# A change to a kernel

A Trainium2 kernel in raw Bass. Each change is traced through the code before it is run; then its result is given, and at the end why.

## The inputs

From the reference program:

~~~python
kernel_name = 'mk_cond_seq_d4_seqx_r4_e9a80c'
~~~

The reference program's inputs, by name, type and shape:

~~~text
x: float32 [4, 512, 288]
cond_1152: float32 [4, 288]
L0_cond_w_adaln: float32 [288, 1728]
L0_cond_b_adaln: float32 [1728]
L0_cond_w_qkv: float32 [288, 864]
L0_cond_b_qkv: float32 [864]
L0_cond_w_proj: float32 [288, 288]
L0_cond_b_proj: float32 [288]
L0_cond_w_gate: float32 [288, 4]
L0_cond_w1: float32 [4, 288, 1152]
L0_cond_b1: float32 [4, 1152]
L0_cond_w2: float32 [4, 1152, 288]
L0_cond_b2: float32 [4, 288]
L1_cond_W_qkv: float32 [288, 864]
L1_cond_b_qkv: float32 [864]
L1_cond_W_proj: float32 [288, 288]
L1_cond_b_proj: float32 [288]
L1_cond_W_fc1: float32 [288, 1152]
L1_cond_b_fc1: float32 [1152]
L1_cond_W_fc2: float32 [1152, 288]
L1_cond_b_fc2: float32 [288]
L1_cond_W_ada: float32 [288, 1728]
L1_cond_b_ada: float32 [1728]
L2_cond_P: float32 [288, 64]
L2_cond_W: float32 [2016, 288]
L2_cond_b: float32 [2016]
L3_cond_ln1_w: float32 [288]
L3_cond_ln1_b: float32 [288]
L3_cond_wq: float32 [288, 288]
L3_cond_wk: float32 [288, 288]
L3_cond_wv: float32 [288, 288]
L3_cond_wo: float32 [288, 288]
L3_cond_wo_b: float32 [288]
L3_cond_ln2_w: float32 [288]
L3_cond_ln2_b: float32 [288]
L3_cond_fc1_w: float32 [288, 1152]
L3_cond_fc1_b: float32 [1152]
L3_cond_fc2_w: float32 [1152, 288]
L3_cond_fc2_b: float32 [288]
L3_cond_ada_w: float32 [288, 1728]
L3_cond_ada_b: float32 [1728]
~~~

## The kernel

This version passes the check below. Parts that the changes do not touch are left out, as marked.

~~~python
from contextlib import ExitStack
import numpy as np
import concourse.bass as bass
from concourse import mybir
ALU = mybir.AluOpType
ACT = mybir.ActivationFunctionType
AX = mybir.AxisListType
F32 = mybir.dt.float32
F32R = mybir.dt.float32r
I32 = mybir.dt.int32
B, N, C = 4, 512, 288
NH = 16
HD = C // NH
HID = 4 * C
NE = 4
RD = 64
P = 128
TT = N // P
KC = 3
CW = C // KC
REP = 4
CR = C - 2 * P
NJ = HID // P
NQ = 3
NJP = NJ // NQ
AHEAD = 3
HG = 4
NG = NH // HG
HT = P // HD
QT = -(-2 * NH // HT)
QR = [HD * min(HT, 2 * NH - HT * i) for i in range(QT)]
NU = TT * HG
# ... lines 33 to 44 left out
FWD_AT = B * NG * len(FWD_KT)
assert FWD_AT + NE * B * len(FWD_J) == RD and B * NG * TT == RD
RSQRT_MAGIC = 0x5F3759DF
def other_work(g, kt, place, prev, nxt, l):
# ... lines 49 to 64 left out
    for kind, arg in work.get((kt, place), []):
        if kind == "P" and g and not nxt:
            continue
        if kind == "R" and g + arg >= NG and not nxt:
            continue
        if kind in ("on", "rb", "ob") and g == 0 and not prev:
            continue
        if kind[:3] in ("T1", "LN1") and not nxt:
            continue
        if kind[:3] in ("pj", "T2", "LN2", "lg", "lt", "top") and not prev:
# ... lines 75 to 83 left out
        for kt in range(TT):
# ... lines 85 to 90 left out
def banks_of_other_work():
    table = {}
    n = 0
    for g in range(NG):
        for kt in range(TT):
            for place in "ABC":
                for kind, arg in other_work(g, kt, place, True, True, 0):
                    if kind[:2] in ("LN", "to", "rb", "HH"):
# ... lines 99 to 101 left out
                for l in range(2):
                    for kind, arg in other_work(g, kt, place, True, True, l):
                        if kind == "HH":
                            table["HH%d" % l, arg] = 6 + (n - 1) % 2
# ... lines 106 to 113 stand in the diff
def kernel_body(nc, a, out):
    modd = nc.dram_tensor("mod_rows", [NL, B, MOD], F32).ap()
    qkd = nc.dram_tensor("qk_rows", [2 * NH, 2, HD, N], F32).ap()
    vd = nc.dram_tensor("skew_rows", [B, RD * RD], F32).ap()
    with ExitStack() as ctx:
        base = [nc.sbuf_base + 31 & ~31]
        def put(name, shape, dt, at):
            size = 4 * int(np.prod(shape[1:]))
            assert at + size <= nc.sbuf_usable_end, (name, at + size)
            return nc.alloc_sbuf_tensor_at(name, shape, dt, offset=at), at + (size + 31 & ~31)
        def keep(name, shape, dt=F32):
            t, base[0] = put(name, shape, dt, base[0])
# ... lines 126 to 128 left out
        h2T = keep("h2T", [P, KC, B * N])
        wqh = keep("wqh", [P, 2, 3 * C], F32R)
        wqraw, _ = put("wqraw", [P, KC, 3 * C], F32, base[0])
# ... lines 132 to 139 left out
        onesr = keep("onesr", [2, CR], F32R)
# ... lines 141 to 143 left out
        lgT, _ = put("lgT", [NE, N], F32, base[0])
        xn = keep("xn", [P, TT, KC * P])
        hTh = keep("hTh", [P, KC, N], F32R)
        wqt, _ = put("wqt", [P, 3 * C], F32R, base[0])
        hTraw, _ = put("hTraw", [P, KC, N], F32, base[0])
        hTl = keep("hTl", [P, KC, N], F32R)
# ... lines 150 to 152 left out
        qk = keep("qk", [P, 2, 2, N], F32R)
        vaug = keep("vaug", [P, TT, NH, 32])
        mx = keep("mx", [P, NG, TT, HG])
        nm = keep("nm", [P, NG, TT, 2 * HG], F32R)
        oc = keep("oc", [P, N])
# ... lines 158 to 160 left out
        nmT = keep("nmT", [2 * HG, N], F32R)
# ... lines 162 to 171 left out
        hC = keep("hC", [CW, RD])
        hS = keep("hS", [CW, RD])
        hs = keep("hs", [CW, 8])
        hmask = keep("hmask", [CW, RD])
# ... lines 176 to 201 stand in the diff
        EUt, at = put("EUt", [RD, B, C], F32, at)
        zT, zat = put("zT", [RD, N], F32, region)
        xT, _ = put("xT", [CW, KC, N], F32, zat)
# ... lines 205 to 211 stand in the diff
        skew, at = put("skew", [RD, B, RD], F32, at)
        sx, at = put("sx", [RD, 2, B, RD], F32, at)
        ey, at = put("ey", [RD, 2, 2, B, RD], F32, at)
        eye8, at = put("eye8", [RD, 2, B, RD], F32, at)
        assert at <= nc.sbuf_usable_end
        ps = ctx.enter_context(nc.psum_tensor("ps", [P, 8, N], F32))
        def bank(i):
            return ps[:, i, :]
# ... lines 220 to 226 stand in the diff
            ld_wp0 ld_wp1 ld_wp2 ld_b2 hi_w w1_ready w2_ready hh_done hs_done
            fc1_mm gf_done gh_done gl_done fc2_mm evac_done gm_done xm_done
            hh_init hh_step hh_ready hh_mm hh_cp hh_up u_tr u_cp eu_mm eu_cp xc_done xt_tr xt_cp z_mm z_cp r_mm xr_done
            out_done setup_done sp_passed pool_passed dve_passed pe_passed""".split()
        S = {n: ctx.enter_context(nc.semaphore(n)) for n in names}
        block = ctx.enter_context(nc.Block())
        @block.sync
        def _(sp):
            for dst, src in ((ident[:, :], a["ident"]), (cols[:, :, :], a["cols"]),
                             (lowmask[:, :, :, :], a["lowmask"]),
                             (wgate[:, :, :], a["w_gate"].rearrange("c p e -> p c e")), (masks[:, :], a["masks"]),
                             (onesr[:, :].bitcast(F32), a["ones"]), (selden[:, :], a["selden"]), (eye8[:, :, :, :], a["eye8"])):
                sp.dma_start(dst, src).then_inc(S["ld_const"], 16)
            sp.dma_start(silu[0:CW, :, :], a["condT"].rearrange("(c p) b -> p c b", p=CW)).then_inc(S["ld_cond"], 16)
            def load_wf(k):
                src = a["w_skew"][:, k * 1024:(k + 1) * 1024]
                sp.dma_start(wf[0:CW, k % 2, 0:2, :], src[0:2 * CW].rearrange("(c p) n -> p c n", p=CW)).then_inc(S[f"ld_wf{k % 2}"], 16)
                sp.dma_start(wf[:, k % 2, 2, :], src[2 * CW:C + 1]).then_inc(S[f"ld_wf{k % 2}"], 16)
            def load_ada(l):
                src = a["w_ada"][l]
                sp.dma_start(ada[0:CW, l % 2, 0:2, :], src[0:2 * CW].rearrange("(c p) n -> p c n", p=CW)).then_inc(S[f"ld_ada{l % 2}"], 16)
                sp.dma_start(ada[:, l % 2, 2, :], src[2 * CW:C + 1]).then_inc(S[f"ld_ada{l % 2}"], 16)
# ... lines 249 to 265 left out
            for l in range(NL):
# ... lines 267 to 269 left out
                if l == 0:
                    sp.wait_ge(S["mod_mm"], 4 * NL)
                else:
                    sp.wait_ge(S["fc2_mm"], NJ * B * (NE + l - 1) + 3)
# ... lines 274 to 310 stand in the diff
                        stack(b + (B * l + (g > 0)), (g + 3) % NG)
                        if g != 1:
                            maxima(b * NG + (G0 + g + 1), (g + 1) % NG)
                for g in range(NG - 1):
# ... lines 315 to 317 left out
                def load_piece(p, k):
                    sp.dma_start(w1raw[:, :, NJP * P * k:NJP * P * (k + 1)],
                                 a["w1"][p][:, :, NJP * P * k:NJP * P * (k + 1)].rearrange("c p n -> p c n")).then_inc(S[f"ld_wp{k}"], 16)
                    sp.dma_start(w2raw[:, NJP * k:NJP * (k + 1), :],
                                 a["w2"][p][NJP * P * k:NJP * P * (k + 1)].rearrange("(j p) n -> p j n", p=P)).then_inc(S[f"ld_wp{k}"], 16)
                def load_bias(p):
                    sp.dma_start(b2b[:, p % 2, :], a["b2"][p].partition_broadcast(P)).then_inc(S["ld_b2"], 16)
                p = 0 if l == 0 else NE + l - 1
                sp.wait_ge(S["st_mm"], NU * (NG * B * (l + 1) - 1))
# ... lines 327 to 334 left out
                for p in range(1, NE if l == 0 else 0):
                    for k in range(NQ):
                        sp.wait_ge(S["fc1_mm"], NJ * (B * p - 1) + NJP * (k + 1))
                        sp.wait_ge(S["fc2_mm"], NJ * (B * p - 1) + NJP * (k + 1) + 3)
# ... lines 339 to 342 left out
            with sp.Fori(0, B) as b:
# ... lines 344 to 348 left out
        def _(pool):
# ... lines 350 to 379 left out
            for j in range(RD):
# ... lines 381 to 392 left out
                if j + 1 < RD:
                    row, rest = hr[:, j + 1:RD], hA[:, :, j + 1:RD]
# ... lines 395 to 409 left out
        def _(pe):
            mm, tr = nc.tensor.matmul, nc.tensor.transpose
            pe.sem_inc(S["tr2_done"], 2 * KC)
            pe.sem_inc(S["pv_done"], 16)
            pe.sem_inc(S["fc2_mm"], 3)
            pe.wait_ge(S["silu_done"], 2)
            for n in range(8):
# ... lines 417 to 420 left out
                for c in range(KC):
                    k = CW + (c == KC - 1)
                    ins = mm(ps[0:B, n % 4, :], silu[0:k, c, :], wf[0:k, (n // 2) % 2, c, (n % 2) * 512:(n % 2) * 512 + 512],
# ... lines 424 to 427 left out
            for l in range(NL):
# ... lines 429 to 431 left out
                for n in range(4):
                    for c in range(KC):
                        k = CW + (c == KC - 1)
                        ins = mm(ps[0:B, 4 + n, 0:MC], silu[0:k, c, :], ada[0:k, l % 2, c, n * MC:(n + 1) * MC],
# ... lines 436 to 452 left out
            def pair_products(to, left, right):
                for h in range(2):
                    for b in range(B):
                        q = (h * B + b) * RD
                        ins = mm(ps[0:RD, to, q:q + RD], left[:, 1 - h, b, :], right[:, h, b, :], start=True, stop=True)
# ... lines 458 to 463 left out
                e = (TAYLOR - 1 + n) % 2
                pair_products(2 + e, ey[:, e], ey[:, e])
            def products(c, wh, wl, h_high, h_low):
# ... lines 467 to 475 stand in the diff
                        pe.wait_ge(S[reads[n][0]], reads[n][1])
                    reads[n] = (sem, value)
                    return n
                def qk_tile(i, tile):
                    n = bank_free("P", tile, "lo_done", i * QT + (tile + 1))
                    rows, o = QR[tile], HT * HD * tile
                    for c in range(KC):
                        if tile == 0:
                            pe.wait_ge(S["h1_ready"], i * KC + (c + 1))
                        for k, (w, h) in enumerate(products(c, wqh, wql, hTh, hTl)):
                            ins = mm(ps[0:rows, n, :], w[:, c, o:o + rows], h[:, c, :], start=(c == 0 and k == 0), stop=(c == KC - 1))
                    ins.then_inc(S["qk_mm"], 1)
                def v_tile(t):
                    n = bank_free("V", t, "v_ready", it * TT + (t + 1))
                    for c in range(KC):
                        for k, (w, h) in enumerate(products(c, wqh, wql, hTh, hTl)):
                            ins = mm(ps[:, n, 0:C], h[:, c, t * P:(t + 1) * P], w[:, c, 2 * C:3 * C], start=(c == 0 and k == 0), stop=(c == KC - 1))
                    ins.then_inc(S["v_mm"], 1)
                def turn_maxima(g):
                    n = bank_free("R", g % NG, "nmT_ready", G + (g + 1))
                    pe.wait_ge(S["nm_ready"], G + (g + 1))
                    for qt in range(TT):
                        ins = tr(ps[0:2 * HG, n, qt * P:(qt + 1) * P], nm[:, g % NG, qt, :].bitcast(F32), ident[:, :])
                    ins.then_inc(S["nm_tr"], 1)
                def row_sums(g):
                    n = bank_free("on", g % NG, "rec_done", G + (g + 1))
                    pe.wait_ge(S["oc_done"], G + (g + 2))
                    for qt in range(TT):
                        ins = mm(ps[:, n, qt * HG:(qt + 1) * HG], oc[:, qt * P:(qt + 1) * P], selden[:, :], start=True, stop=True)
                    ins.then_inc(S["on_mm"], 1)
                def turn_reciprocals(g):
                    n = bank_free("ob", g % NG, "oT_ready", G + (g + 2))
                    pe.wait_ge(S["rbc_ready"], G + (g + 1))
                    for qt in range(TT):
                        ins = tr(ps[:, n, qt * P:(qt + 1) * P], rbc[:, qt, :, :].rearrange("p h r -> p (h r)"), ident[:, :])
                    ins.then_inc(S["ob_tr"], 1)
                def turn_layernorm(which, c, i):
                    ready, done, read = (("xn1_ready", "tr1_done", "h1r_done"), ("xn2_ready", "tr2_done", "h2_ready"))[which - 1]
# ... lines 514 to 520 left out
                    ins.then_inc(S[done], 1)
                def projection(t, i):
# ... lines 523 to 525 left out
                    for g in range(NG):
                        ins = mm(ps[:, n, 0:C], oT[:, g, t * P:(t + 1) * P], wproj[:, g, :], start=(g == 0), stop=(g == NG - 1))
                    ins.then_inc(S["pj_mm"], 1)
                def gate_logits(i, bb):
                    n = bank_free("lg", 0, "lg_cp", i + 1)
                    pe.wait_ge(S["h2_ready"], i * KC + KC)
                    for c in range(KC):
                        ins = mm(ps[0:NE, n, :], wgate[:, c, :], h2T[:, c, bass.ds(bb * N, N)], start=(c == 0), stop=(c == KC - 1))
# ... lines 534 to 540 left out
                def reflect(s):
                    done = b * (FWD_AT // B) + s if l == 0 else b * (RD // B) + (RD + s)
                    n = bank_free(f"HH{l}", s, "hh_cp", done + 1)
                    wait_alone(pe, S["hh_ready"], done + 1, S["pe_passed"])
# ... lines 545 to 567 stand in the diff
                    if kt == 0:
                        pe.wait_ge(S["oc_done"], G + (g + 1))
                    if g == 0:
                        pe.wait_ge(S["v_ready"], it * TT + (kt + 1))
                    for i in range(HG):
                        ins = mm(ps[32 * i:32 * i + 32, 4, :], vaug[:, kt, g % NG * HG + i, :], pT[:, kt % 2 * HG + i, :],
                                 start=(kt == 0), stop=(kt == TT - 1), tile_position=(0, 32 * i))
                    ins.then_inc(S["pv_done"], 1)
                def tiles(g, kt, which):
                    for i in which:
                        score_tiles(g, kt, (i,))
                        if g + 2 < NG or nxt:
                            max_tiles(g + 2, kt, (i,), 2 * NU)
                def others(g, kt, place):
                    for kind, arg in other_work(g, kt, place, prev, nxt, l):
# ... lines 583 to 604 left out
                def pv(g, kt):
                    if kt:
                        value_products(g, kt - 1)
                    elif g or prev:
                        value_products(g - 1, TT - 1)
                def all_read():
                    for sem, value in reads.values():
                        pe.wait_ge(S[sem], value)
                def start():
# ... lines 614 to 621 left out
                    pe.wait_ge(S["wq_ready"], l + 1)
                    for tile in range(QT - 1):
# ... lines 624 to 626 left out
                    for g in range(2):
                        for qt in range(TT):
                            max_tiles(g, qt, range(HG), 0)
                            if l == 0 and TT * g + qt < DOUBLINGS - KC - QT + 1:
                                double(KC + QT - 1 + TT * g + qt)
                    turn_maxima(0)
# ... lines 633 to 639 stand in the diff
                    turn_reciprocals(NG - 1)
                    for t in range(TT):
                        projection(t, it)
                    p = 0 if l == 0 else NE + l - 1
# ... lines 644 to 650 left out
                    all_read()
                return start, steps, end
            def fc1(p, first, it, j):
                if first and j % NJP == 0:
                    pe.wait_ge(S["w1_ready"], NQ * p + j // NJP + 1)
                pe.wait_ge(S["gh_done"], it * NJ + (j + 1))
                o = j * P
                for c in range(KC):
                    if j == 0:
                        pe.wait_ge(S["hs_done"], it * KC + (c + 1))
                    for n, (w, h) in enumerate(products(c, w1h, w1l, hh, hl)):
                        ins = mm(bank(j % 3), w[:, c, o:o + P], h[:, c, :], start=(c == 0 and n == 0), stop=(c == KC - 1))
                ins.then_inc(S["fc1_mm"], 1)
            def fc2(p, first, it, j):
                if first and j % NJP == 0:
                    pe.wait_ge(S["w2_ready"], NQ * p + j // NJP + 1)
                pe.wait_ge(S["gl_done"], it * NJ + (j + 4))
                for t in range(TT):
                    if j == 0:
                        pe.wait_ge(S["evac_done"], it * TT + (t + 1))
                    for n, (g, w) in enumerate(((gh, w2h), (gh, w2l), (gl, w2h))):
                        ins = mm(ps[:, 4 + t, 0:C], g[:, j % 3, t * P:(t + 1) * P], w[:, j, :], start=(j == 0 and n == 0),
                                 stop=(j == NJ - 1 and n == 2))
                ins.then_inc(S["fc2_mm"], 1)
            def mlp(p, b, first, prev, done, moe):
                it = b + B * p
                for j in range(NJ):
                    if j >= done:
                        fc1(p, first, it, j)
                    if j == 1 and prev:
                        fc2(p - first, False, it - 1, NJ - 1)
                    if j >= 2:
                        fc2(p, first, it, j - 2)
# ... lines 684 to 687 left out
                fc2(p, first, it, NJ - 2)
            def rotation_matrices():
# ... lines 690 to 694 left out
                for b in range(B):
                    ins = mm(ps[0:RD, 4 + b, 0:C], GE[:, b, :], hU[:, :], start=True, stop=True)
                ins.then_inc(S["eu_mm"], 1)
                pe.wait_ge(S["eu_cp"], 1)
            def rotation():
                pe.wait_ge(S["evac_done"], TT * B * (NE + 1) + TT)
                for b in range(B):
# ... lines 702 to 711 left out
                    for c in range(KC):
                        pe.wait_ge(S["xt_cp"], b * KC + (c + 1))
                        ins = mm(ps[0:RD, 3, :], U[:, c, :], xT[:, c, :], start=(c == 0), stop=(c == KC - 1))
                    ins.then_inc(S["z_mm"], 1)
                    pe.wait_ge(S["z_cp"], b + 1)
                    for t in range(TT):
                        if b:
                            pe.wait_ge(S["xr_done"], (b - 1) * TT + t + 1)
                        ins = mm(ps[:, 4 + t, 0:C], zT[:, t * P:(t + 1) * P], EUt[:, b, :], start=True, stop=True)
                        ins.then_inc(S["r_mm"], 1)
            for l in range(NL):
# ... lines 723 to 734 stand in the diff
                    p = e if l == 0 else NE + l - 1
                    mlp(p, 0, True, e > 0, 0 if e else AHEAD, l == 0)
                    with pe.Fori(1, B) as b:
                        mlp(p, b, False, True, 0, l == 0)
                fc2(p, False, B * p + B - 1, NJ - 1)
        @block.scalar
        def _(act):
# ... lines 742 to 755 left out
            def qkv_weights_high(l):
                act.wait_ge(S["ld_w"], 48 * (l + 1))
                A(wqh[:, :, :], wqraw[:, 0:2, :], ACT.Copy).then_inc(S["wq_hi"], 1)
                A(wqt[:, :], wqraw[:, 2, :], ACT.Copy).then_inc(S["wq_hi"], 1)
            for l in range(NL):
# ... lines 761 to 769 left out
                A(modx[:, :, :].rearrange("b s (r c) -> b s r c", c=CR), modsb[:, :].rearrange("b (s c) -> b s c", c=C)[:, :, 2 * P:C].unsqueeze(2)
                  .to_broadcast([B, 6, REP, CR]), ACT.Copy).then_inc(S["mod_rep"], 1)
                act.dma_start(modd[l], modsb[:, :]).then_inc(S["mod_stored"], 16)
            def hidden_tile(l, e, it, j):
                act.wait_ge(S["fc1_mm"], it * NJ + (j + 1))
                act.wait_ge(S["gl_done"], it * NJ + (j + 1))
                act.wait_ge(S["fc2_mm"], it * NJ + (j + 1))
                gelu, bias = ACT.Gelu if l == 2 else ACT.Gelu_apprx_tanh, cols[:, l, COL_FC + NJ * e + j:COL_FC + NJ * e + j + 1]
                A(gf[:, j % 3, :], bank(j % 3), gelu, bias=bias).then_inc(S["gf_done"], 1)
                A(gh[:, j % 3, :], bank(j % 3), gelu, bias=bias).then_inc(S["gh_done"], 1)
            def products_out(n, done, cols=2 * RD):
                act.wait_ge(S["hh_mm"], done + 1)
                A(hR[:, 0:cols], ps[0:CW, n, 0:cols], ACT.Copy).then_inc(S["hh_cp"], 1)
            def weights_high(p, k):
                act.wait_ge(S[f"ld_wp{k}"], 32 * (p + 1))
                o = slice(NJP * P * k, NJP * P * (k + 1))
                if NQ * p + k:
                    act.wait_ge(S["w1_ready"], NQ * p + k)
                A(w1h[:, :, o], w1raw[:, 0:2, o], ACT.Copy).then_inc(S["hi_w"], 1)
                A(w1t[:, :], w1raw[:, 2, o], ACT.Copy).then_inc(S["hi_w"], 1)
                A(w2h[:, NJP * k:NJP * (k + 1), :], w2raw[:, NJP * k:NJP * (k + 1), :], ACT.Copy).then_inc(S["hi_w"], 1)
            def attention_work(l, b, prev, nxt):
# ... lines 792 to 805 stand in the diff
                    if which == 1:
                        act.wait_ge(S["v_mm"], i * TT) if not (isinstance(i, int) and i == 0) else None
                        dst = hTraw[:, c, :]
                    else:
                        dst = h2T[:, c, bass.ds(bb * N, N)]
                    A(dst, ps[:, BANK[f"T{which}", c], :], ACT.Identity, bias=modcol[:, l, 2 * which - 2, c, bass.ds(bb, 1)],
                      scale=modcol[:, l, 2 * which - 1, c, bass.ds(bb, 1)]).then_inc(S[("h1r_done", "h2_ready")[which - 1]], 1)
                def split_high(c, i):
                    act.wait_ge(S["h1r_done"], i * KC + (c + 1))
                    A(hTh[:, c, :], hTraw[:, c, :], ACT.Copy).then_inc(S["h1h_done"], 1)
                def spread_reciprocals(g):
                    act.wait_ge(S["rec_done"], G + (g + 1))
                    A(rbc[:, :, :, :], rsm[:, :, :].unsqueeze(3).to_broadcast([P, TT, HG, 32]), ACT.Copy).then_inc(S["rbc_ready"], 1)
                def sums_out(g):
                    act.wait_ge(S["pv_done"], G * TT + (TT * (g + 1) + 16))
                    act.wait_ge(S["oT_ready"], G + (g + 1))
                    A(oc[:, :], bank(4), ACT.Copy).then_inc(S["oc_done"], 1)
                def exps(g, kt, which):
                    if not nxt and g == NG - 1 and kt == TT - 1 and which[0] == 0:
                        weights_high(0 if l == 0 else NE + l - 1, 0)
                    for i in which:
                        act.wait_ge(S["st_mm"], G * NU + (NU * g + kt * HG + i + 1))
                        act.wait_ge(S["pv_done"], G * TT + (TT * g + kt + 15))
                        A(pT[:, kt % 2 * HG + i, :], bank(2 + i % 2), ACT.Exp, scale=SCALE).then_inc(S["exp_done"], 1)
# ... lines 830 to 835 left out
                def reflect_out(s):
                    done = b * (FWD_AT // B) + s if l == 0 else b * (RD // B) + (RD + s)
                    products_out(BANK[f"HH{l}", s], done, (2 - l) * RD)
                def others(g, kt, place):
                    for kind, arg in other_work(g, kt, place, prev, nxt, l):
# ... lines 841 to 857 left out
                def pv(g, kt):
                    if kt == 0 and (g or prev):
                        sums_out(g - 1)
                def start():
# ... lines 862 to 864 left out
                    for tile in range(QT - 1):
# ... lines 866 to 880 left out
            def mlp(l, e, p, b, first, last, done=0):
                it = b + B * p
                for j in range(NJ):
                    for k in weights_at(j, first, last):
                        weights_high(p + (k == 0), k)
                    if j >= done:
# ... lines 887 to 889 left out
            for l in range(NL):
# ... lines 891 to 900 left out
                        A(zT[:, :], ps[0:RD, 3, :], ACT.Copy).then_inc(S["z_cp"], 1)
                act.wait_ge(S["md_step"], 18 * (l + 1))
                act.wait_ge(S["wq_ready"], l + 1)
                attention_work(l, 0, False, True)[0]()
# ... lines 905 to 911 stand in the diff
                if l == 1:
                    act.wait_ge(S["u_tr"], 1)
                    A(hU[:, :], ps[0:RD, 3, 0:C], ACT.Copy).then_inc(S["u_cp"], 1)
                    act.wait_ge(S["eu_mm"], 1)
                    A(EUt[:, :, :], ps[0:RD, 4:8, 0:C], ACT.Copy).then_inc(S["eu_cp"], 1)
                passes = NE if l == 0 else 1
                for e in range(passes):
                    p = e if l == 0 else NE + l - 1
                    mlp(l, e, p, 0, True, False, 0 if e else AHEAD)
                    with act.Fori(1, B - 1) as b:
# ... lines 922 to 926 left out
        def _(dve):
# ... lines 928 to 934 left out
            def layernorm(which, i, b, eps, parts, xn_free=None):
# ... lines 936 to 943 left out
                for part in parts:
                    if part in "ab":
                        for t in (0, 1) if part == "a" else (2, 3):
                            step(V.bn_stats(stats[:, t, :], xrow(b, t)), t == TT - 1)
                    if part == "c":
# ... lines 949 to 953 left out
                    if part in "def":
# ... lines 955 to 957 left out
                    if part == "g":
                        assert k[0] == LN_STEPS, k
                        if xn_free:
                            dve.wait_ge(*xn_free)
                    if part in "gh":
                        for t in (0, 1) if part == "g" else (2, 3):
                            V.tensor_scalar(xn[:, t, 0:C], xrow(b, t), mv[:, t, 0:1], y[:, t:t + 1],
                                            ALU.subtract, ALU.mult).then_inc(S[f"xn{which}_ready"], 1)
                    if part == "h":
                        dve.wait_ge(S[f"xn{which}_ready"], i * TT + TT)
                        V.tensor_copy(xn[:, :, C:KC * P].rearrange("p t (r c) -> p t r c", c=CR),
                                      xn[:, :, 2 * P:C].unsqueeze(2).to_broadcast([P, TT, REP - 1, CR])).then_inc(S[f"xc{which}_ready"], 1)
# ... lines 970 to 986 left out
            def qkv_weights_low(l):
                dve.wait_ge(S["wq_hi"], 2 * (l + 1))
                V.tensor_tensor(wql[:, 0:2, :], wqraw[:, 0:2, :], wqh[:, :, :].bitcast(F32), ALU.subtract)
                V.scalar_tensor_tensor(out=wql[:, 2, :], in0=wqt[:, :].bitcast(F32), scalar=masks[:, 1:2], in1=wqraw[:, 2, :],
                                       op0=ALU.mult, op1=ALU.add).then_inc(S["wq_ready"], 1)
# ... lines 992 to 1023 left out
            def hidden_low(it, j):
                dve.wait_ge(S["gh_done"], it * NJ + (j + 4))
                V.tensor_tensor(gl[:, j % 3, :], gf[:, j % 3, :], gh[:, j % 3, :].bitcast(F32), ALU.subtract).then_inc(S["gl_done"], 1)
            def split_input(i, b):
                if not (isinstance(i, int) and i == 0):
                    dve.wait_ge(S["fc1_mm"], i * NJ)
                for c in range(KC):
                    V.tensor_copy(hh[:, c, :], h2T[:, c, bass.ds(b * N, N)]).then_inc(S["hh_done"], 1)
                for c in range(KC):
                    dve.wait_ge(S["hh_done"], i * KC + (c + 1))
                    src = h2T[:, c, bass.ds(b * N, N)]
                    if c < 2:
                        V.tensor_tensor(hl[:, c, :], src, hh[:, c, :].bitcast(F32), ALU.subtract).then_inc(S["hs_done"], 1)
                    else:
                        V.scalar_tensor_tensor(out=hl[:, c, :], in0=hh[:, c, :].bitcast(F32), scalar=masks[:, 0:1], in1=src,
                                               op0=ALU.mult, op1=ALU.add).then_inc(S["hs_done"], 1)
            def weights_low(p, k):
                o, q = slice(NJP * P * k, NJP * P * (k + 1)), slice(NJP * k, NJP * (k + 1))
# ... lines 1042 to 1044 left out
                V.scalar_tensor_tensor(out=w1l[:, 2, o], in0=w1t[:, :].bitcast(F32), scalar=masks[:, 1:2], in1=w1raw[:, 2, o],
                                       op0=ALU.mult, op1=ALU.add).then_inc(S["w1_ready"], 1)
                dve.wait_ge(S["hi_w"], n + 3)
                V.tensor_tensor(w2l[:, q, :], w2raw[:, q, :], w2h[:, q, :].bitcast(F32), ALU.subtract).then_inc(S["w2_ready"], 1)
            def attention_work(l, b, prev, nxt):
                G, it = b * NG + B * NG * l, b + B * l
                def low_part(i, tile):
                    dve.wait_ge(S["hi_done"], i * QT + (tile + 1))
                    rows, slot = QR[tile], tile % 2
                    V.scalar_tensor_tensor(out=qk[0:rows, slot, 1, :], in0=ps[0:rows, BANK["P", tile], :], scalar=cols[0:rows, l, tile:tile + 1],
                                           in1=qk[0:rows, slot, 0, :].bitcast(F32), op0=ALU.add, op1=ALU.subtract).then_inc(S["lo_done"], 1)
                def split_h1(i, c):
                    dve.wait_ge(S["h1h_done"], i * KC + (c + 1))
                    if c < 2:
                        V.tensor_tensor(hTl[:, c, :], hTraw[:, c, :], hTh[:, c, :].bitcast(F32), ALU.subtract).then_inc(S["h1_ready"], 1)
# ... lines 1060 to 1069 stand in the diff
                    dve.wait_ge(S["nh_done"], G + (g + 1))
                    V.scalar_tensor_tensor(out=nm[:, g % NG, :, HG:2 * HG], in0=mx[:, g % NG, :, :], scalar=-1.0,
                                           in1=nm[:, g % NG, :, 0:HG].bitcast(F32), op0=ALU.mult, op1=ALU.subtract).then_inc(S["nm_ready"], 1)
                def v_out(t):
                    dve.wait_ge(S["v_mm"], it * TT + (t + 1))
                    dve.wait_ge(S["pv_done"], it * 16 + 16)
                    V.tensor_tensor(vaug[:, t, :, 0:HD], ps[:, BANK["V", t], 0:C].rearrange("p (h d) -> p h d", h=NH),
                                    vbias[:, :].rearrange("p (h d) -> p h d", h=NH), ALU.add).then_inc(S["v_ready"], 1)
                def reciprocals(g):
                    dve.wait_ge(S["on_mm"], G + (g + 1))
                    V.reciprocal(rsm[:, :, :].rearrange("p t h -> p (t h)"), ps[:, BANK["on", g % NG], 0:NU]).then_inc(S["rec_done"], 1)
                def normalise(g):
                    dve.wait_ge(S["ob_tr"], G + (g + 1))
# ... lines 1083 to 1089 left out
                def tiles(g, kt, which):
                    if not nxt and g == NG - 1 and kt == TT - 1 and which[0] == 0:
                        weights_low(0 if l == 0 else NE + l - 1, 0)
                    if g + 2 < NG or nxt:
                        maxima(g + 2, kt, which, 2 * NU)
                        if kt == TT - 1 and which[-1] == HG - 1:
                            negate(g + 2)
                def others(g, kt, place):
                    for kind, arg in other_work(g, kt, place, prev, nxt, l):
# ... lines 1099 to 1112 left out
                        elif kind[:3] == "LN2":
                            layernorm(2, it - 1, b - 1, EPS[l], kind[3], (S["tr1_done"], it * KC + (2 * KC if nxt else KC)))
# ... lines 1115 to 1135 left out
                def end():
                    reciprocals(NG - 1)
                    normalise(NG - 1)
                    dve.wait_ge(S["st_mm"], NU * NG * B * (l + 1))
# ... lines 1140 to 1149 left out
            def top2(b, lt_bank):
# ... lines 1151 to 1161 left out
                V.tensor_tensor(e1, lg, tkm[:, 0, :].unsqueeze(2).to_broadcast([P, TT, NE]), ALU.subtract).then_inc(S["tk_in"], 1)
# ... lines 1163 to 1172 left out
                step(V.tensor_reduce(tkm[:, 1, :], sel, AX.X, ALU.add))
                V.reciprocal(tkm[:, 0, :], tkm[:, 1, :]).then_inc(S["tk_r"], 1)
                dve.wait_ge(S["tk_r"], b + 1)
                V.tensor_tensor(cw[:, bass.ds(b * TT, TT), :], sel, tkm[:, 0, :].unsqueeze(2).to_broadcast([P, TT, NE]),
                                ALU.mult).then_inc(S["cw_ready"], 1)
                assert k[0] == 9, k
            def bias_out(p, i):
                dve.wait_ge(S["fc2_mm"], i * NJ + (NJ + 3))
                if not (isinstance(i, int) and i == 0):
                    dve.wait_ge(S["xm_done"], i * TT)
                for t in range(TT):
                    V.tensor_tensor(tmp[:, t, :], ps[:, 4 + t, 0:C], b2b[:, p % 2, :], ALU.add).then_inc(S["evac_done"], 1)
            def add_mlp(l, e, i, b, t):
                dve.wait_ge(S["evac_done"], i * TT + (TT + t + 1))
                src = tmp[:, t, :]
                if l == 0:
                    V.scalar_tensor_tensor(out=src, in0=src, scalar=cw[:, bass.ds(b * TT + t, 1), e:e + 1].rearrange("p a n -> p (a n)"),
                                           in1=gate_row(b), op0=ALU.mult, op1=ALU.mult).then_inc(S["gm_done"], 1)
                else:
                    V.tensor_tensor(src, src, gate_row(b), ALU.mult).then_inc(S["gm_done"], 1)
                dve.wait_ge(S["gm_done"], i * TT + (t + 1))
                V.tensor_tensor(xrow(b, t), xrow(b, t), src, ALU.add).then_inc(S["xm_done"], 1)
            def mlp(l, e, p, b, prev, next_batch, first, last, ahead=False, done=0):
                it = b + B * p
                for j in range(NJ):
                    for k in weights_at(j, first, last):
                        weights_low(p + (k == 0), k)
                    if j == NJ - 1 and next_batch is not None:
# ... lines 1201 to 1205 left out
                    if j >= done:
                        hidden_low(it, j)
                    if prev is not None:
                        if j == 1:
                            bias_out(prev[0], it - 1)
                        if 2 <= j < 2 + TT:
                            add_mlp(l, prev[1], it - 1, prev[2], j - 2)
            dve.wait_ge(S["mod_stored"], 16 * NL)
            for l in range(NL):
# ... lines 1215 to 1219 left out
                        if b < 2:
                            dve.wait_ge(S["xr_done"], TT)
                            layernorm(1, B * l, 0, EPS[l], ("abcd", "efgh")[b])
                dve.wait_ge(S["ld_gate"], 32 * l + 16)
# ... lines 1224 to 1230 stand in the diff
                dve.wait_ge(S["ld_gate"], 32 * l + 32)
                dve.wait_ge(S["h2_ready"], KC * B * (l + 1))
                passes = NE if l == 0 else 1
                for e in range(passes):
# ... lines 1235 to 1237 left out
                    with dve.Fori(1, B - 1) as b:
# ... lines 1239 to 1246 left out
def kernel(**inputs):
# ... lines 1248 to 1251 left out
    def split_heads(w, bias):
        o = np.zeros((NH, 32, C), f)
        o[:, :HD] = w.reshape(NH, HD, C)
        o[0, HD] = bias
        return o.reshape(NG, P, C)
    def chunks(w, times):
        o = np.zeros((KC, P, w.shape[1]), f)
        o[0:2] = w[:2 * P].reshape(2, P, -1)
        for i in range(times):
            o[2, CR * i:CR * (i + 1)] = w[2 * P:]
        return o
    def by_group(w):
        qk = w[:, :2 * C].reshape(-1, 2, NG, HG * HD).transpose(0, 2, 1, 3).reshape(-1, 2 * C)
        return np.concatenate([qk, w[:, 2 * C:]], 1)
# ... lines 1266 to 1275 left out
    for l in range(NL):
        for i in range(QT):
            cols[:QR[i], l, i] = by_group(qkv_b[l][None])[0, HT * HD * i:HT * HD * i + QR[i]]
        for i, v in enumerate(ln[l]):
            cols[:, l, COL_LN + KC * i:COL_LN + KC * (i + 1)] = chunks(v[:, None], REP)[:, :, 0].T
        for e, v in enumerate(fc1_b[l]):
            cols[:, l, COL_FC + NJ * e:COL_FC + NJ * (e + 1)] = v.reshape(NJ, P).T
# ... lines 1283 to 1312 left out
~~~

## The check

Each version is built for the chip and then run in the instruction-level simulator with its race detector on. The run must end, and the outputs must be finite and agree with the reference within bounds. A version can fail by a data race, a semaphore race, a deadlock, NaN or inf, wrong values, a read of memory that it has not written, or a refusal by the build. The simulator fills memory that was never written with NaN and refuses most reads of bytes that still belong to an earlier tile.

## Change 1, to the kernel above

~~~diff
--- before.py
+++ after.py
@@ -106,8 +106,15 @@
     return table
 BANK = banks_of_other_work()
 MAX_BANKS = (0, 1, 5)
+HALF = P // 2
+NPAIR = NH // 2
+KMAX = 3 * HD
+KROW = KMAX + 2
+HEAD = (1, 0, 3, 2)
 def weights_at(j, first, last):
     return [k for k, at, when in ((0, 6, last), (1, 0, first), (2, 4, first)) if when and j == at]
+def stored(i, tile):
+    return 32 * (i * ((QT + 1) // 2 if tile % 2 == 0 else QT // 2) + tile // 2 + 1)
 def wait_alone(eng, sem, value, passed):
     eng.wait_ge(sem, value)
     eng.sem_inc(passed, 1)
@@ -176,26 +183,29 @@
         hones = keep("hones", [CW, CW])
         hr = keep("hr", [CW, 2 * RD])
         region = base[0]
-        qs, at = put("qs", [P, NH, N], F32R, region)
-        ks, at = put("ks", [P, NH, N], F32R, at)
+        qs, at = put("qs", [P, 2, NPAIR, N], F32R, region)
+        ks, at = put("ks", [P, 2, NPAIR, N], F32R, at)
         oT, at = put("oT", [P, NG, N], F32, at)
         pT, at = put("pT", [P, 2 * HG, N], F32, at)
         shared = at
+        last_q = region + 2 * NH * N * 4 - NPAIR * N * 4 - 2 * N * 4
+        last_k = region + 2 * NH * N * 4 - 2 * N * 4
         w1h, at = put("w1h", [P, 2, HID], F32R, region)
         w1l, at2 = put("w1l", [P, KC, HID], F32R, at)
         w1raw, at = put("w1raw", [P, KC, HID], F32, at)
-        w1t, at = put("w1t", [P, NJP * P], F32R, at)
-        hh, at = put("hh", [P, KC, N], F32R, at)
-        assert region + 3 * HG * N * 4 <= at <= region + NH * N * 4
-        w2h, at = put("w2h", [P, NJ, C], F32R, region + NH * N * 4)
+        w2h, at = put("w2h", [P, NJ, C], F32R, at)
         w2l, at2 = put("w2l", [P, NJ, C], F32R, at)
         w2raw, at = put("w2raw", [P, NJ, C], F32, at)
-        assert at <= region + (NH + 3 * HG) * N * 4
+        assert at <= last_q
+        hh, at = put("hh", [P, KC, N], F32R, at)
         hl, at = put("hl", [P, KC, N], F32R, at)
+        b2b, at = put("b2b", [P, 2, C], F32, at)
+        assert at >= last_q + 2 * N * 4
+        w1t, at = put("w1t", [P, NJP * P], F32R, at)
+        assert at <= last_k
         gf, at = put("gf", [P, 3, N], F32, at)
         gh, at = put("gh", [P, 3, N], F32R, at)
         gl, at = put("gl", [P, 3, N], F32R, at)
-        b2b, at = put("b2b", [P, 2, C], F32, at)
         hU, _ = put("hU", [RD, C], F32, at)
         tmp, at = put("tmp", [P, TT, C], F32, at)
         assert at <= shared
@@ -205,7 +215,7 @@
         assert at <= shared
         ada, at = put("ada", [CW + 1, 2, KC, MOD], F32, region)
         wf, at = put("wf", [CW + 1, 2, KC, 1024], F32, at)
-        assert at >= region + 2 * NH * N * 4
+        assert at >= last_k + 2 * N * 4
         vsb, at = put("vsb", [B, 2, 512], F32, at)
         modsb, at = put("modsb", [B, MOD], F32, at)
         modx, at = put("modx", [B, 6, P], F32, at)
@@ -220,7 +230,7 @@
         names = """ld_const ld_x ld_cond ld_wf0 ld_wf1 ld_ada0 ld_ada1 ld_skew ld_gate ld_w ld_p silu_done
             skew_mm skew_out skew_stored0 skew_stored1 sk_tr sk_dve ex_mm ex_ev mod_mm mod_cp mod_rep mod_stored mod_tr md_step
             ln1_step ln2_step xn1_ready xn2_ready xc1_ready xc2_ready tr1_done tr2_done h1_ready h2_ready
-            h1r_done h1h_done wq_hi wq_ready qk_mm hi_done lo_done qk_st stack_ld0 stack_ld1 stack_ld2 stack_ld3 ones_ld
+            h1r_done h1h_done wq_hi wq_ready qk_mm hi_done lo_done qk_st0 qk_st1 stack_ld0 stack_ld1 stack_ld2 stack_ld3 ones_ld
             v_mm v_ready max_mm mx_done nh_done nm_ready nm_tr nmT_ready nm_ld0 nm_ld1 st_mm exp_done pv_done
             oc_done on_mm rec_done rbc_ready ob_tr oT_ready pj_mm xa_g xa_done
             lg_mm lg_cp lg_tr tk_step tk_in tk_exp tk_r cw_ready
@@ -274,37 +284,44 @@
                 if l:
                     sp.wait_ge(S["xm_done"], TT * B * (NE + l - 1))
                 sp.dma_start(gates[:, :, :], modd[l, :, 2 * C:3 * C].partition_broadcast(P)).then_inc(S["ld_gate"], 16)
-                sp.dma_start(ks[4 * HD:4 * HD + 2, :, :].rearrange("r h (t n) -> r (h t) n", n=CR).bitcast(F32),
-                             onesr[:, :].bitcast(F32).unsqueeze(1).to_broadcast([2, NH * N // CR, CR])).then_inc(S["ones_ld"], 16)
+                for e in range(2):
+                    sp.dma_start(ks[HALF * e + KMAX:HALF * e + KROW, :, :, :].rearrange("r a h (t n) -> r (a h t) n", n=CR).bitcast(F32),
+                                 onesr[:, :].bitcast(F32).unsqueeze(1).to_broadcast([2, NH * N // CR, CR])).then_inc(S["ones_ld"], 16)
                 def store_tile(i, tile):
                     o = HT * tile
-                    if not (isinstance(i, int) and i == 0):
+                    if i:
                         for g in range(o // (2 * HG), (o + QR[tile] // HD - 1) // (2 * HG) + 1):
-                            wait_alone(sp, S[f"stack_ld{g}"], i * 80, S["sp_passed"])
+                            sp.wait_ge(S[f"stack_ld{g}"], i * 128)
                     for part, done in enumerate(("hi_done", "lo_done")):
-                        wait_alone(sp, S[done], i * QT + (tile + 1), S["sp_passed"])
-                        sp.dma_start(qkd[o:o + QR[tile] // HD, part], qk[0:QR[tile], tile % 2, part, :].bitcast(F32)).then_inc(S["qk_st"], 16)
-                    wait_alone(sp, S["qk_st"], i * 32 * QT + 32 * (tile + 1), S["sp_passed"])
+                        sp.wait_ge(S[done], i * QT + tile + 1)
+                        sp.dma_start(qkd[o:o + QR[tile] // HD, part], qk[0:QR[tile], tile % 2, part, :].bitcast(F32)).then_inc(S[f"qk_st{tile % 2}"], 16)
                 def stack(i, g):
                     if g == 0:
                         store_tile(i, 0)
                     store_tile(i, g + 1)
-                    wait_alone(sp, S["pv_done"], i * NU + (TT * g + TT), S["sp_passed"])
-                    heads, o = slice(HG * g, HG * g + HG), 2 * HG * g
-                    for to, row, src in ((qs, 0, qkd[o:o + HG]), (qs, 2, qkd[o:o + HG]), (ks, 0, qkd[o + HG:o + 2 * HG]),
-                                         (ks, 2, qkd[o + HG:o + 2 * HG, 1:2]), (ks, 3, qkd[o + HG:o + 2 * HG, 0:1])):
-                        src = src.rearrange("h a d n -> (a d) h n")
-                        sp.dma_start(to[HD * row:HD * row + src.shape[0], heads, :].bitcast(F32), src).then_inc(S[f"stack_ld{g}"], 16)
+                    for tile in (g, g + 1):
+                        sp.wait_ge(S[f"qk_st{tile % 2}"], stored(i, tile))
+                    if i % B >= 2:
+                        sp.wait_ge(S["st_mm"], NU * (NG * (i - 2) + g + 1))
+                    o = 2 * HG * g
+                    for to, row, src in ((qs, 0, qkd[o:o + HG]), (qs, 2 * HD, qkd[o:o + HG, 0:1]), (ks, 0, qkd[o + HG:o + 2 * HG, 0:1]),
+                                         (ks, HD, qkd[o + HG:o + 2 * HG])):
+                        for e in range(2):
+                            part = src.rearrange("(p e) a d n -> e (a d) p n", e=2)[e]
+                            at = HALF * e + row
+                            sp.dma_start(to[at:at + part.shape[0], i % 2, 2 * g:2 * g + 2, :].bitcast(F32), part).then_inc(S[f"stack_ld{g}"], 16)
                 def maxima(G, g):
                     sp.wait_ge(S["nmT_ready"], G + 1)
                     for row in range(2):
-                        sp.dma_start(qs[4 * HD + row:4 * HD + row + 1, HG * g:HG * g + HG, :].bitcast(F32),
-                                     nmT[HG * row:HG * row + HG, :].bitcast(F32)).then_inc(S[f"nm_ld{g % 2}"], 16)
+                        for e in range(2):
+                            at = HALF * e + KMAX + row
+                            sp.dma_start(qs[at:at + 1, G // NG % 2, 2 * g:2 * g + 2, :].bitcast(F32),
+                                         nmT[HG * row + 2 * e:HG * row + 2 * e + 2, :].bitcast(F32)).then_inc(S[f"nm_ld{g % 2}"], 16)
                 G0 = NG * B * l
                 for g in range(3):
                     stack(B * l, g)
                 maxima(G0, 0)
-                with sp.Fori(0, B - 1) as b:
+                for b in range(B - 1):
                     for g in range(NG):
                         if g == 1:
                             maxima(b * NG + (G0 + g + 1), g + 1)
@@ -467,9 +484,8 @@
                 return ((wh, h_high), (wh, h_low), (wl, h_high)) if c < 2 else ((wl, h_low),)
             def over_partitions(n, cols):
                 mm(ps[0:CW, n, 0:cols], hones[:, :], hr[:, 0:cols], start=True, stop=True).then_inc(S["hh_mm"], 1)
-            def attention_work(l, b, prev, nxt):
+            def attention_work(l, b, prev, nxt, reads):
                 G, it = b * NG + B * NG * l, b + B * l
-                reads = {}
                 def bank_free(kind, key, sem, value):
                     n = BANK[kind, key]
                     if n in reads:
@@ -545,23 +561,27 @@
                     over_partitions(n, (2 - l) * RD)
                 def max_tiles(g, qt, which, first):
                     if qt == 0 and which[0] == 0:
-                        pe.wait_ge(S[f"stack_ld{g % NG}"], G * 20 + (80 * (g // NG) + 80))
+                        pe.wait_ge(S[f"stack_ld{g % NG}"], 128 * (it + g // NG + 1))
                     for i in which:
                         u = NU * g + qt * HG + i
                         v = u - first
                         if u >= 3 or not isinstance(G, int) or G > 0:
                             pe.wait_ge(S["mx_done"], G * NU + (u - min(v, 2)))
-                        h = (g % NG) * HG + i
-                        ins = mm(bank(MAX_BANKS[v % 3]), qs[0:4 * HD, h, qt * P:(qt + 1) * P], ks[0:4 * HD, h, :], start=True, stop=True)
+                        h = (g % NG) * HG + HEAD[i]
+                        at, buf = HALF * (h % 2), (b + g // NG) % 2
+                        ins = mm(bank(MAX_BANKS[v % 3]), qs[at:at + KMAX, buf, h // 2, qt * P:(qt + 1) * P], ks[at:at + KMAX, buf, h // 2, :],
+                                 start=True, stop=True, tile_position=(at, 0))
                         ins.then_inc(S["max_mm"], 1)
                 def score_tiles(g, kt, which):
                     if kt == 0 and which[0] == 0:
-                        pe.wait_ge(S[f"nm_ld{g % 2}"], G * 16 + (32 * (g // 2) + 32))
-                        pe.wait_ge(S["ones_ld"], 16 * (l + 1))
+                        pe.wait_ge(S[f"nm_ld{g % 2}"], G * 32 + 64 * (g // 2) + 64)
+                        pe.wait_ge(S["ones_ld"], 32 * (l + 1))
                     for i in which:
                         h = g * HG + i
                         pe.wait_ge(S["exp_done"], G * NU + (NU * g + kt * HG + i + 1))
-                        ins = mm(bank(2 + i % 2), ks[0:4 * HD + 2, h, kt * P:(kt + 1) * P], qs[0:4 * HD + 2, h, :], start=True, stop=True)
+                        at = HALF * (h % 2)
+                        ins = mm(bank(2 + i % 2), ks[at:at + KROW, b % 2, h // 2, kt * P:(kt + 1) * P], qs[at:at + KROW, b % 2, h // 2, :],
+                                 start=True, stop=True, tile_position=(at, 0))
                         ins.then_inc(S["st_mm"], 1)
                 def value_products(g, kt):
                     pe.wait_ge(S["exp_done"], G * NU + (NU * g + kt * HG + HG + 2))
@@ -633,7 +653,6 @@
                     all_read()
                 def steps():
                     walk(tiles, others, pv)
-                    all_read()
                 def end():
                     value_products(NG - 1, TT - 1)
                     row_sums(NG - 1)
@@ -723,12 +742,13 @@
                 if l == 2:
                     rotation()
                 pe.wait_ge(S["ld_w"], 48 * (l + 1))
-                attention_work(l, 0, False, True)[0]()
-                attention_work(l, 0, False, True)[1]()
-                with pe.Fori(1, B - 1) as b:
-                    attention_work(l, b, True, True)[1]()
-                attention_work(l, B - 1, True, False)[1]()
-                attention_work(l, B - 1, True, False)[2]()
+                reads = {}
+                attention_work(l, 0, False, True, reads)[0]()
+                attention_work(l, 0, False, True, reads)[1]()
+                for b in range(1, B - 1):
+                    attention_work(l, b, True, True, reads)[1]()
+                attention_work(l, B - 1, True, False, reads)[1]()
+                attention_work(l, B - 1, True, False, reads)[2]()
                 if l == 1:
                     rotation_matrices()
                 for e in range(NE if l == 0 else 1):
@@ -792,14 +812,14 @@
                 G, it = b * NG + B * NG * l, b + B * l
                 def high_part(i, tile):
                     act.wait_ge(S["qk_mm"], i * QT + (tile + 1))
-                    if not (isinstance(i, int) and i == 0 and tile < 2):
-                        act.wait_ge(S["qk_st"], i * 32 * QT + 32 * max(0, tile - 1))
+                    if stored(i, tile) > 32:
+                        act.wait_ge(S[f"qk_st{tile % 2}"], stored(i, tile) - 32)
                     rows = QR[tile]
                     A(qk[0:rows, tile % 2, 0, :], ps[0:rows, BANK["P", tile], :], ACT.Identity, bias=cols[0:rows, l, tile:tile + 1]).then_inc(S["hi_done"], 1)
                 def maxima_out(g):
                     act.wait_ge(S["nm_tr"], G + (g + 1))
                     if not (isinstance(G, int) and G + g == 0):
-                        act.wait_ge(S[f"nm_ld{(g - 1) % 2}"], G * 16 + (32 * ((g - 1) // 2) + 32))
+                        act.wait_ge(S[f"nm_ld{(g - 1) % 2}"], G * 32 + 64 * ((g - 1) // 2) + 64)
                     A(nmT[:, :], ps[0:2 * HG, BANK["R", g % NG], :], ACT.Copy).then_inc(S["nmT_ready"], 1)
                 def layernorm_out(which, c, i, bb):
                     act.wait_ge(S[f"tr{which}_done"], i * KC + (c + 1 + 2 * KC * (which == 2)))
@@ -905,7 +925,7 @@
                 if l == 0:
                     act.wait_ge(S["setup_done"], 1)
                 attention_work(l, 0, False, True)[1]()
-                with act.Fori(1, B - 1) as b:
+                for b in range(1, B - 1):
                     attention_work(l, b, True, True)[1]()
                 attention_work(l, B - 1, True, False)[1]()
                 attention_work(l, B - 1, True, False)[2]()
@@ -1060,10 +1080,12 @@
                     else:
                         V.scalar_tensor_tensor(out=hTl[:, c, :], in0=hTh[:, c, :].bitcast(F32), scalar=masks[:, 0:1], in1=hTraw[:, c, :],
                                                op0=ALU.mult, op1=ALU.add).then_inc(S["h1_ready"], 1)
+                def column(i):
+                    return HEAD[i] % 2 * 2 + HEAD[i] // 2
                 def maxima(g, qt, which, first):
                     for i in which:
                         dve.wait_ge(S["max_mm"], G * NU + (NU * g + qt * HG + i + 1))
-                        V.tensor_reduce(mx[:, g % NG, qt, i:i + 1], bank(MAX_BANKS[(NU * g + qt * HG + i - first) % 3]), AX.X, ALU.max).then_inc(S["mx_done"], 1)
+                        V.tensor_reduce(mx[:, g % NG, qt, column(i):column(i) + 1], bank(MAX_BANKS[(NU * g + qt * HG + i - first) % 3]), AX.X, ALU.max).then_inc(S["mx_done"], 1)
                 def negate(g):
                     dve.wait_ge(S["mx_done"], G * NU + NU * (g + 1))
                     V.tensor_scalar(nm[:, g % NG, :, 0:HG], mx[:, g % NG, :, :], -1.0, None, ALU.mult).then_inc(S["nh_done"], 1)
@@ -1224,7 +1246,7 @@
                 dve.wait_ge(S["ld_w"], 48 * (l + 1))
                 attention_work(l, 0, False, True)[0]()
                 attention_work(l, 0, False, True)[1]()
-                with dve.Fori(1, B - 1) as b:
+                for b in range(1, B - 1):
                     attention_work(l, b, True, True)[1]()
                 attention_work(l, B - 1, True, False)[1]()
                 attention_work(l, B - 1, True, False)[2]()
~~~

### Trace

1. Hunks in order.
- Constants: HD=18, so KMAX=54, KROW=56, HALF=64, NPAIR=8; HEAD and `stored` are new.
- SBUF: `qs`/`ks` become [P,2,8,512]; the MLP buffers move; four asserts use `last_q` and `last_k`.
- Semaphores: `qk_st` splits into `qk_st0/1`.
- SP: ones, store, stack and maxima loads; `wait_alone` becomes a plain wait; the `pv_done` wait becomes an `st_mm` wait; the loop is unrolled.
- PE: `reads` is passed in, max and score operands sit in partition halves with `tile_position`, `all_read()` leaves `steps`, the loop is unrolled.
- ACT: new waits on `qk_st*` and `nm_ld*`, loop unrolled.
- DVE: `mx` column permuted, loop unrolled.

2. Layout in bytes from `region`. qs is 0..32768, ks 32768..65536, oT to 73728, pT to 90112 = `shared`. w1h 0..9216. w1l and w1raw both start at 9216 (w1l returns `at2`), ending at 23040. w2h ends at 33408; w2l and w2raw share 33408..43776. hh ends at 49920, hl at 56064, b2b at 58368, w1t at 59904, gf at 66048, gh at 72192, gl at 78336, tmp at 82944, EUt at 87552. `last_q` evaluates to 45056 and `last_k` to 61440. The asserts 43776<=45056, 58368>=49152, 59904<=61440 and 87552<=90112 hold. wf ends at 66048>=65536.

3. Is `last_q` right? The last group (batch 3, buffer 1, pairs 6,7) lies in qs at 16384+12288 = 28672..32768, not at 45056, so the assert guards the wrong place. What is written there early? Printed early DMA targets are w1raw (9216..23040) and w2raw (33408..43776): neither touches 28672..32768. The overlap is with w2h, which ACT writes. Piece 0, called inside `exps` on the last kt, covers 23040..26496: qs buffer 1 pairs up to 4, groups 1 and 2, whose scores are finished. Pieces 1 and 2 (26496..33408) come from `weights_at` at j=0 and j=4 of `mlp`, after ACT has waited `st_mm` for the last score. The misplaced bound costs nothing.

4. The other targets. SP waits `S["st_mm"], NU * (NG * B * (l + 1) - 1)`, so only the final group's scores remain, and its max tiles ran during g=1. w1raw reaches qs buffer 1 pair 3; w2raw is in ks buffer 0 (batch 2). b2b covers ks buffer 1 pairs 3 and 4; w1t covers pairs 4 and 5 partly, below the last group's 61440. gf crosses 61440 but follows ACT's last `st_mm` wait. gh/gl over oT and pT follow `fc1_mm`, which PE produces after projections; TensorE completes matmuls in program order, as the Trainium skill's TensorE page states. The exact loading order in lines 327 to 334 is left out.

5. Do the new ones rows 54,55 harm anything, since old rows were 72,73? The write covers 32768..65536 after `mod_mm` (layer 0) or `xm_done` (later). At layer 2, rotation uses zT and xT in 0..8192 and EUt at 82944 on, none inside ks. ada and wf were read by earlier PE matmuls. The destination merges to 16*16=256 blocks of 32, equal to `NH * N // CR`. Two DMAs give 32, matching `32 * (l + 1)`.

6. Stack contents. Half e holds head 2p+e at pair 2g+p. qs rows 0..35 are hi,lo and 36..53 hi; ks rows 0..17 hi and 18..53 hi,lo. The product is hi*hi + lo*hi + hi*lo. Only lo*lo is lost, a second-order term. All 54 rows in both halves are written; rows 54,55 come from maxima and ones, so no NaN row is read. Eight DMAs give 128, matching `128 * (it + g // NG + 1)`.

7. Store semaphores. QT=5: three even tiles, two odd. `stored(0,0)=32`, `stored(0,4)=96`, `stored(1,0)=128`, `stored(1,1)=96`. ACT for tile 2 waits qk_st0>=32; for i=1 tile 0 it waits 96, which is tile 4 of i=0, the previous user of slot 0. Can later increments meet a wait early? Tile 2's stores need its `hi_done`, which follows ACT's wait; on SP, stack waits on tiles g and g+1 before issuing the next store. One tile per parity is in flight. Group g needs heads 8g..8g+7, in tiles g and g+1 (seven heads each): closed.

8. Reuse of buffers. Batch i overwrites i-2 after `NU * (NG * (i - 2) + g + 1)`, all scores of that group; its max tiles came earlier. For i%B of 0 or 1 the layer-start waits cover the region. `stack_ld` increments for i follow `store_tile`'s wait of i*128: tile 1 covers groups 0,1, tile 2 groups 1,2, tile 3 groups 2,3, tile 4 group 3. So every group's previous round is complete before its next one. No circular wait appears: at b=1 the stack of batch 2 needs batch 0 scores only.

9. Maxima. `HEAD` 1,0,3,2 gives columns 2,0,3,1: heads 0,2,1,3 in columns 0..3. The DMA takes `HG * row + 2 * e` for two rows, pairs p=0,1 of half e: correct. Four DMAs give 64 per group and 128 per batch, equal to G*32. At g=0 ACT waits nm_ld1>=G*32, the prior batch total. `G // NG % 2` agrees with PE's `b % 2` since B=4 is even; at g=3 the call uses b+1.

10. Row tiles. Operands at 64..119 carry `tile_position=(64,0)`, matching their start partition as the Trainium skill's TensorE page requires. Its PSUM page warns that different row tiles must not write one bank at once. Scores use bank 2 for half 0 and bank 3 for half 64. Max tiles rotate over 0,1,5, each reuse gated by `mx_done`: v=3 waits for v=0. A score and its paired max use opposite halves but different banks. Step boundaries restart at v=0 with all earlier reductions waited for.

11. Removing `all_read()`. `reads` now survives across batches, so the first user of bank 6 or 7 in batch b+1 waits for the last reader recorded in batch b. The values are absolute (G, it), so they stay correct. Bank 4 is guarded by `oc_done`, banks 2 and 3 by `exp_done`. Start and end keep `all_read()`. Python integer b makes slices static; the `isinstance` tests still select the wait for every nonzero index. `sp_passed` has no printed waiter.

12. Forecast: no fault survived. The riskiest access is w2h over the last group's qs at 28672..32768, closed by `act.wait_ge(S["st_mm"], ...)` in `exps` before pieces 1 and 2. Residual doubt lies in the left-out loads and in how the builder takes the 54-row tile at partition 64.

Verdict before the run: it passes the check (chance of passing: 80 in 100).

### Result

The version passed the check. It also gave the right result on a Trainium2 chip.

## Why change 1 passed

A near version failed with a semaphore race:

~~~text
SemaphoreRace: Activation (I-14610) waits for semaphore $143 qk_st >= 32, which can be met by SP (I-172) (incremented it to 16), SP (I-174) (incremented it to 32) and also by SP (I-176) (incremented it to 48), SP (I-178) (incremented it to 64): on hardware the wait may pass after either.
~~~

From that version to this one:

~~~diff
--- before.py
+++ after.py
@@ -114,4 +114,6 @@
 def weights_at(j, first, last):
     return [k for k, at, when in ((0, 6, last), (1, 0, first), (2, 4, first)) if when and j == at]
+def stored(i, tile):
+    return 32 * (i * ((QT + 1) // 2 if tile % 2 == 0 else QT // 2) + tile // 2 + 1)
 def wait_alone(eng, sem, value, passed):
     eng.wait_ge(sem, value)
@@ -229,5 +231,5 @@
             skew_mm skew_out skew_stored0 skew_stored1 sk_tr sk_dve ex_mm ex_ev mod_mm mod_cp mod_rep mod_stored mod_tr md_step
             ln1_step ln2_step xn1_ready xn2_ready xc1_ready xc2_ready tr1_done tr2_done h1_ready h2_ready
-            h1r_done h1h_done wq_hi wq_ready qk_mm hi_done lo_done qk_st stack_ld0 stack_ld1 stack_ld2 stack_ld3 ones_ld
+            h1r_done h1h_done wq_hi wq_ready qk_mm hi_done lo_done qk_st0 qk_st1 stack_ld0 stack_ld1 stack_ld2 stack_ld3 ones_ld
             v_mm v_ready max_mm mx_done nh_done nm_ready nm_tr nmT_ready nm_ld0 nm_ld1 st_mm exp_done pv_done
             oc_done on_mm rec_done rbc_ready ob_tr oT_ready pj_mm xa_g xa_done
@@ -293,10 +295,11 @@
                     for part, done in enumerate(("hi_done", "lo_done")):
                         sp.wait_ge(S[done], i * QT + tile + 1)
-                        sp.dma_start(qkd[o:o + QR[tile] // HD, part], qk[0:QR[tile], tile % 2, part, :].bitcast(F32)).then_inc(S["qk_st"], 16)
+                        sp.dma_start(qkd[o:o + QR[tile] // HD, part], qk[0:QR[tile], tile % 2, part, :].bitcast(F32)).then_inc(S[f"qk_st{tile % 2}"], 16)
                 def stack(i, g):
                     if g == 0:
                         store_tile(i, 0)
                     store_tile(i, g + 1)
-                    sp.wait_ge(S["qk_st"], i * 32 * QT + 32 * (g + 2))
+                    for tile in (g, g + 1):
+                        sp.wait_ge(S[f"qk_st{tile % 2}"], stored(i, tile))
                     if i % B >= 2:
                         sp.wait_ge(S["st_mm"], NU * (NG * (i - 2) + g + 1))
@@ -810,6 +813,6 @@
                 def high_part(i, tile):
                     act.wait_ge(S["qk_mm"], i * QT + (tile + 1))
-                    if not (isinstance(i, int) and i == 0 and tile < 2):
-                        act.wait_ge(S["qk_st"], i * 32 * QT + 32 * max(0, tile - 1))
+                    if stored(i, tile) > 32:
+                        act.wait_ge(S[f"qk_st{tile % 2}"], stored(i, tile) - 32)
                     rows = QR[tile]
                     A(qk[0:rows, tile % 2, 0, :], ps[0:rows, BANK["P", tile], :], ACT.Identity, bias=cols[0:rows, l, tile:tile + 1]).then_inc(S["hi_done"], 1)
~~~

The easiest place to break was `high_part`: ACT refills slot `tile % 2` of `qk` while SP's stores of that slot may still be reading it.

In the near version all stores raised one `qk_st`, and ACT waited `i * 32 * QT + 32 * max(0, tile - 1)`, which is 32 for tile 2. The message shows 32 being met by I-172 and I-174, or by I-176 and I-178. The message does not name the tiles, but SP's order in `stack` and the counts 16 to 64 make these the high and low stores of tiles 0 and 1. Tile 1's increments could therefore release slot 0 early.

The rule comes from the message and from the Trainium skill's DMA page: one semaphore per in-flight slot, because DMAs sharing one can fill each other's count.

Here the stores raise `S[f"qk_st{tile % 2}"]`. ACT waits `stored(i, tile) - 32`: 32 for tile 2 on `qk_st0`, which only tile 0 has then raised, since tile 2's stores need `hi_done` from behind that wait. Tile 3 waits 32 on `qk_st1`. Batch 1's tile 0 waits 96, tile 4's total. SP also waits for tiles g and g+1 before the next store.

The earlier kernel kept one `qk_st` safe with `wait_alone(sp, S["qk_st"], ...)` after every tile, so two tiles never overlapped. The simulator and a chip run both passed.

The trace in hindsight. The forecast was right. Step 7 decided it: it saw slot parity, ACT's waits of 32 and 96, and one tile per parity in flight on that parity's own semaphore; the near version had the same two slots but lacked the semaphore per slot. One detail of step 7 is off: tile 4 holds four heads, not seven, but group 3 is still covered by tiles 3 and 4. Recounting gives QT 5, `stored(1,0)` 128, `stored(1,1)` 96, 128 per stack round, 64 maxima increments per group, and w2h at 23040..33408.

Step 12 ranked w2h as riskiest; the near run points instead to the `qk` slots of step 7. The pass settles the builder's acceptance of the 54-row operands at partition 64. Step 4's exact load order and step 8's layer-start waits rested partly on left-out lines. Step 3's misplaced `last_q` is true of the passing version and harmless there.

To carry over. When a per-tile DMA wait is removed so that stores of two slots can be in flight, check that the slots' reuse waits do not share a semaphore which the other slot's increments can fill. Then check that the next increment on each slot's semaphore is ordered after that wait or after the increments that the wait counts.
